# A change to a kernel

A Trainium2 kernel in Tile. Each change is traced through the code before it is run; then its result is given, and at the end why.

## The inputs

From the reference program:

~~~python
kernel_name = 'mk_seq_postln_d2_jaxref_r8_8b5587'
~~~

The reference program's inputs, by name, type and shape:

~~~text
L0_attn_x: float32 [16, 256, 128]
L0_attn_Wq: float32 [128, 128]
L0_attn_Wk: float32 [128, 128]
L0_attn_Wv: float32 [128, 128]
L0_attn_Eq: float32 [129, 8]
L0_attn_Ek: float32 [129, 8]
L0_attn_Ev: float32 [129, 8]
L0_ffn_Wqkv: float32 [6, 128, 3072]
L0_ffn_q_scale: float32 [6, 64]
L0_ffn_k_scale: float32 [6, 64]
L0_ffn_Wo: float32 [6, 1024, 128]
L0_ffn_ln_g: float32 [6, 128]
L0_ffn_ln_b: float32 [6, 128]
L0_ffn_W1: float32 [6, 128, 682]
L0_ffn_b1: float32 [6, 682]
L0_ffn_W2: float32 [6, 341, 128]
L0_ffn_b2: float32 [6, 128]
L1_attn_Wqkv: float32 [128, 384]
L1_attn_bqkv: float32 [384]
L1_attn_Wout: float32 [128, 128]
L1_attn_bout: float32 [128]
L1_ffn_gate_w: float32 [128, 8]
L1_ffn_w1: float32 [8, 128, 64]
L1_ffn_b1: float32 [8, 64]
L1_ffn_w2: float32 [8, 64, 128]
L1_ffn_b2: float32 [8, 128]
~~~

## The kernel

This version passes the check below. Parts that the changes do not touch are left out, as marked.

~~~python
import math
from contextlib import ExitStack
from types import SimpleNamespace
import numpy as np
import concourse.bass as bass
import concourse.tile as tile
from concourse import mybir
from concourse.masks import make_identity
from concourse._compat import with_exitstack
F32 = mybir.dt.float32
AF = mybir.ActivationFunctionType
ALU = mybir.AluOpType
AX = mybir.AxisListType
PSUM = bass.MemoryType.PSUM
DRAM = bass.MemoryType.DRAM
P = 128
NB, S, D = 16, 256, 128
NT = S // P
H, HD = 16, 8
MAXD = 64
NREL = 2 * MAXD + 1
NEXT = 2 * S - 1
NTAB = 2 * P - 4
DEPTH = 6
DH = 64
INNER = H * DH
DI = 341
WIN = 32
QK_SCALE = 8.0
NE, EC = 8, 64
LN_EPS = 1e-5
NEG = -1e30
ENGINES = (
# ... lines 34 to 38 left out
def shape_constants():
# ... lines 40 to 74 left out
    c["hmask"] = np.tile(np.repeat(np.eye(4, dtype=f), HD, axis=0), (4, 1))
# ... lines 76 to 84 left out
    c["lower"] = np.ascontiguousarray(np.tile(low.reshape(1, -1), (P, 1)))
    return {k: np.ascontiguousarray(v, dtype=f) for k, v in c.items()}
def bcast(ap, shape):
    return ap.to_broadcast(list(shape))
@with_exitstack
def transformer_kernel(ctx: ExitStack, tc: tile.TileContext, I, out: bass.AP):
    nc = tc.nc
    V, A, G, T = nc.vector, nc.scalar, nc.gpsimd, nc.tensor
    const = ctx.enter_context(tc.tile_pool(name="const", bufs=1))
    xp = ctx.enter_context(tc.tile_pool(name="xp", bufs=1))
    lnp = ctx.enter_context(tc.tile_pool(name="lnp", bufs=4))
    p2 = ctx.enter_context(tc.tile_pool(name="p2", bufs=2, space=PSUM))
    p1 = ctx.enter_context(tc.tile_pool(name="p1", bufs=4, space=PSUM))
    def big():
        return p2.tile([P, 1024], F32, name="big")
    def small():
        return p1.tile([P, 512], F32, name="small")
    flip = [0]
    def evac(o, i):
        flip[0] += 1
        if flip[0] % 3:
            A.copy(o, i)
        else:
            V.tensor_copy(o, i)
    ident = const.tile([P, P], F32, name="ident")
    make_identity(nc, ident)
    mhalf = const.tile([P, 1], F32, name="mhalf")
    V.memset(mhalf, -0.5)
    xb = [xp.tile([P, NT, D], F32, name=f"xb{b}") for b in range(NB)]
    def inv_sqrt(o, i):
        G.tensor_tensor(o, i, bcast(mhalf, i.shape), ALU.pow)
    def layernorm(o, i):
        st = lnp.tile([P, 6], F32, name="ln_st")
        V.bn_stats(st, i)
        mv = lnp.tile([P, 2], F32, name="ln_mv")
        V.bn_aggr(mv, st)
        ve = lnp.tile([P, 1], F32, name="ln_ve")
        V.tensor_scalar_add(ve, mv[:, 1:2], LN_EPS)
        rs = lnp.tile([P, 1], F32, name="ln_rs")
        inv_sqrt(rs, ve)
        V.tensor_scalar(o, i, mv[:, 0:1], rs, ALU.subtract, ALU.mult)
    def load_weights(i, what):
        if what in "qkv":
            at = "qkv".index(what) * INNER
            t = wq.tile([P, INNER], F32, name=f"w_{what}")
            nc.sync.dma_start(t, I["L0_ffn_Wqkv"][i, :, at : at + INNER])
        elif what == "o":
            t = wq.tile([P, INNER // P, D], F32, name="w_o")
            nc.sync.dma_start(t, I["L0_ffn_Wo"][i].rearrange("(c p) f -> p c f", p=P))
        elif what == "w1":
            t = wp.tile([P, 2 * DI], F32, name="w_1")
            nc.sync.dma_start(t, I["L0_ffn_W1"][i])
        else:
            t = wp.tile([P, 3, D], F32, name="w_2")
# ... lines 139 to 143 left out
    def constants(what):
        t = wq.tile([P, INNER], F32, name=f"w_{what}")
# ... lines 146 to 164 left out
    def in_order(first, engines=ENGINES):
        last = {}
        for ins in list(nc.cur_bb.bb.instructions)[first:]:
            if ins.engine not in engines:
                continue
            if ins.engine in last:
                tc.add_manual_dep(
# ... lines 172 to 179 left out
    env = SimpleNamespace(
        big=big,
        small=small,
        evac=evac,
        ident=ident,
        inv_sqrt=inv_sqrt,
        layernorm=layernorm,
# ... lines 187 to 191 left out
    wp = ctx.enter_context(tc.tile_pool(name="wp", bufs=2))
    wq = ctx.enter_context(tc.tile_pool(name="wq", bufs=1))
    env.after = constants
    with tc.tile_pool(name="xap", bufs=1) as xap:
        xa = [xap.tile([P, NT, D], F32, name=f"xa{b}") for b in range(NB)]
# ... lines 197 to 199 left out
def relative_attention(tc, I, xb, env):
    nc = tc.nc
    V, A, G, T = nc.vector, nc.scalar, nc.gpsimd, nc.tensor
    big, small, ident = env.big, env.small, env.ident
    layernorm = env.layernorm
    scale = 1.0 / HD**0.5
    NU = 8
    C0 = P - 4
    E0 = MAXD - 4
    with ExitStack() as ctx:
        rq3, rk3, rkc3 = [None] * 3, [None] * 3, [None] * 3
        def terms(pool, k):
            rq3[k] = pool.tile([P, H, 2, P], F32, name=f"r_rq{k}")
            rk3[k] = pool.tile([P, H, P], F32, name=f"r_rk{k}")
            rkc3[k] = pool.tile([P, H, P], F32, name=f"r_rkc{k}")
        one = ctx.enter_context(tc.tile_pool(name="r_fst", bufs=1))
        terms(one, 1)
        spots = {n: one.tile([P, H, NT, 2, 4, 4], F32, name=f"r_d{n}") for n in "kq"}
        tq = one.tile([P, NTAB], F32, name="r_tq")
        tk = one.tile([P, NTAB], F32, name="r_tk")
        tqc = [one.tile([P, P - 4], F32, name=f"r_tqc{k}") for k in range(2)]
        tkc = [one.tile([P, P - 4], F32, name=f"r_tkc{k}") for k in range(2)]
        held = ctx.enter_context(tc.tile_pool(name="r_rows", bufs=2, space=DRAM))
        pp = one.tile([P, P], F32, name="r_pp")
        ppc = one.tile([P, MAXD], F32, name="r_ppc")
        w = {n: one.tile([P, D], F32, name=f"r_w{n}") for n in "kq"}
        terms(ctx.enter_context(tc.tile_pool(name="r_snd", bufs=1)), 0)
        one = ctx.enter_context(tc.tile_pool(name="r_one", bufs=1))
        w["v"] = one.tile([P, D], F32, name="r_wv")
        mask4 = one.tile([P, 4], F32, name="r_mask4")
        pick = one.tile([P, 4, P], F32, name="r_pick")
        eqb = one.tile([P, 2], F32, name="r_eqb")
        ekb = one.tile([P, 2], F32, name="r_ekb")
        tv = one.tile([P, P, HD], F32, name="r_tv")
        tvc = one.tile([P, MAXD, HD], F32, name="r_tvc")
        evs = one.tile([P, NT, HD], F32, name="r_evs")
        spread = one.tile([P, 2, NT, H, 32], F32, name="r_spread")
        terms(one, 2)
        fea = ctx.enter_context(tc.tile_pool(name="r_fea", bufs=2))
        def load_x(b):
            nc.sync.dma_start(xb[b], I["L0_attn_x"][b].rearrange("(t p) f -> p t f", p=P))
        def of(three, b, lc):
            return three[lc * (1 + b % 2)]
        st = {b: {} for b in range(NB)}
        def turn(b):
            ps = small()
            for t in range(NT):
                T.transpose(ps[:, t * P : (t + 1) * P], xb[b][:, t, :], ident)
            xT = fea.tile([P, S], F32, name="r_xT")
            A.copy(xT, ps[:, 0:S])
            st[b]["xT"] = xT
        def project(b):
            ps = small()
            for j, n in enumerate("qk"):
                T.matmul(
                    ps[:, j * S : (j + 1) * S], lhsT=w[n], rhs=st[b]["xT"], start=True, stop=True
                )
            q = fea.tile([P, S], F32, name="r_q")
            A.copy(q, ps[:, 0:S])
            k = one.tile([P, S], F32, name="r_k")
# ... lines 260 to 263 left out
        def shift(b):
            q, qe = st[b]["q"], fea.tile([P, S], F32, name="r_qe")
            for t in range(NT):
                L = slice(t * P, (t + 1) * P)
                G.tensor_scalar(qe[:, L], q[:, L], eqb[:, t : t + 1], None, ALU.add)
            st[b]["qe"] = qe
        def spread_k(b, lc):
            ks = one.tile([P, 4, 2, P], F32, name=f"r_ks{lc}")
            k, mc = st[b]["k"], 1 - lc
            m4 = bcast(mask4.unsqueeze(2), (P, 4, P))
            G.tensor_mul(ks[:, :, 0], bcast(k[:, lc * P : (lc + 1) * P].unsqueeze(1), (P, 4, P)), m4)
            ke = one.tile([P, P], F32, name="r_ke")
            G.tensor_scalar(ke, k[:, mc * P : (mc + 1) * P], ekb[:, mc : mc + 1], None, ALU.add)
            G.tensor_mul(ks[:, :, 1], bcast(ke.unsqueeze(1), (P, 4, P)), m4)
            st[b]["ks", lc] = ks
        def project_v(b):
# ... lines 280 to 289 left out
            for t in range(NT):
                i = ps[:, t * P : (t + 1) * P].rearrange("p (a q d) -> p a q d", a=4, q=4)
                for kind in range(2):
# ... lines 293 to 296 left out
                    else:
                        e = evs[:, t].unsqueeze(1).unsqueeze(1)
                        V.tensor_add(o, i, bcast(e, (P, 4, 4, HD)))
        def rows_of(s_, r):
            return r if s_ else r ^ 2
        def rearranged(b, n):
            there(b, n)
            back(b, n)
        def there(b, n):
            f = one.tile([P, 4, NT, 2, 16], F32, name="r_perm")
# ... lines 307 to 311 left out
            o = st[b]["rows", n] = held.tile([4 * HD, H, 64], F32, name=f"r_rows{n}")
# ... lines 313 to 317 left out
        def back(b, n):
            o = st[b].pop(("rows", n))
            for r in range(4):
                nc.sync.dma_start(
                    spots[n][32 * r : 32 * r + 32].rearrange("p h t s g i -> p (h t s g i)"),
                    bass.AP(
                        o.tensor,
                        o.offset + HD * r * H * 64,
                        [[0, 4], [H * 64, HD], [1, H * 64]],
                    ),
                )
        def diagonal(b, n):
            d = spots[n].rearrange("p h t s g i -> p (h t s g) i")
            G.tensor_mul(d, d, bcast(mask4.unsqueeze(1), (P, 256, 4)))
            st[b]["d", n] = spots[n]
        def diagonals(table, d, s_):
            both = big()
            ps = [both[:, 0:512], both[:, 512:1024], small(), small()]
            for g in range(4):
                for c in range(4):
                    r = rows_of(s_, c)
                    o = C0 - 4 * (16 * s_ + 4 * c + g)
                    rows = slice(32 * r, 32 * r + 32)
                    T.matmul(
                        ps[c][:, 128 * g : 128 * g + 128],
                        lhsT=table[rows, o : o + P],
                        rhs=d[rows].rearrange("p h t s g i -> p (h t) s g i")[:, :, s_, g, :],
                        start=True,
                        stop=True,
                    )
            for n, p_ in ((8, both), (4, ps[2]), (4, ps[3])):
                at = 64 * s_ + (0 if n == 8 else 32 if p_ is ps[2] else 48)
                p_ = p_.rearrange("p (g h t i) -> p t g h i", g=n, t=NT, i=4)
                for t in range(NT):
                    yield t, at, n, p_[:, t]
        def corners(tables, d, halves, upper, phase):
            ps = big()
            for g in range(4):
                for x in range(2):
                    at = 8 * phase + 4 * x + g
                    for k in range(2):
                        t, s_ = halves[k]
                        r = rows_of(s_, at // 4)
                        rows = slice(32 * r, 32 * r + 32)
                        o0 = 64 * (k ^ upper)
                        T.matmul(
                            ps[o0 : o0 + 64, 512 * x + 64 * g : 512 * x + 64 * g + 64],
                            lhsT=tables[k][rows, E0 - 4 * at : E0 - 4 * at + 64],
                            rhs=d[rows, :, t, s_, g, :],
                            start=True,
                            stop=True,
                        )
            return ps.rearrange("p (x c) -> p x c", x=2)[:, :, 0:256].rearrange(
                "p x (g h i) -> p x g h i", g=4, i=4
            )
        def rq_half(b, s_):
            for t, m0, n, p_ in diagonals(tq, st[b]["d", "k"], s_):
                o = of(rq3, b, t)[:, :, 0, m0 : m0 + 4 * n]
                A.copy(o.rearrange("p h (g i) -> p g h i", i=4), p_)
        def rq_corners(b, phase):
            ps = corners(tqc, st[b]["d", "k"], ((1, 0), (0, 1)), 1, phase)
            for t in range(NT):
                rows = slice(MAXD * (1 - t), MAXD * (1 - t) + MAXD)
                m0 = MAXD * t + 32 * phase
                A.copy(
                    of(rq3, b, t)[rows, :, 1, m0 : m0 + 32].rearrange(
                        "p h (x g i) -> p x g h i", x=2, i=4
                    ),
                    ps[rows],
                )
        def rk_half(b, s_):
            for t, l0, n, p_ in diagonals(tk, st[b]["d", "q"], s_):
                pc = pp[:, l0 : l0 + 4 * n].rearrange("p (g i) -> p g i", i=4).unsqueeze(2)
                o = of(rk3, b, t)[:, :, l0 : l0 + 4 * n]
                V.tensor_add(
                    o.rearrange("p h (g i) -> p g h i", i=4), p_, bcast(pc, (P, n, H, 4))
                )
        def rk_corners(b, phase):
            ps = corners(tkc, st[b]["d", "q"], ((0, 1), (1, 0)), 0, phase)
            m = slice(32 * phase, 32 * phase + 32)
            pc = ppc[:, m].rearrange("p (x g i) -> p x g i", x=2, i=4).unsqueeze(3)
            for k in range(2):
                rows, l0 = slice(MAXD * k, MAXD * k + MAXD), MAXD * (1 - k) + 32 * phase
                V.tensor_add(
                    of(rkc3, b, k)[rows, :, l0 : l0 + 32].rearrange(
                        "p h (x g i) -> p x g h i", x=2, i=4
                    ),
                    ps[rows],
                    bcast(pc[rows], (MAXD, 2, 4, H, 4)),
                )
        def heads(u):
            lc, ap, x = u // 4, u // 2 % 2, u % 2
            return lc, [8 * ap + 4 * k + 2 * x + j for k in range(2) for j in range(2)]
        def weights(b, u):
            lc, hs = heads(u)
            s_ = st[b]
            if u % 4 == 0:
                st[b, lc] = {"den": two.tile([P, H], F32, name="r_den")}
            L = slice(lc * P, (lc + 1) * P)
            ps = big().rearrange("p (k j o s) -> p k j o s", k=2, j=2, o=2)
            for o in range(2):
                for j, h in enumerate(hs):
                    T.matmul(
                        ps[:, j // 2, j % 2, o],
                        lhsT=of(rkc3 if o else rk3, b, lc)[:, h, :],
                        rhs=ident,
                        is_transpose=True,
                        start=(o == 0 and j % 2 == 0),
                        stop=False,
                    )
            for o in range(2):
                for k in range(2):
                    a, x = hs[2 * k] // 4, hs[2 * k] % 4
                    r = slice(32 * a, 32 * a + 32)
                    T.matmul(
                        ps[:, k, :, o],
                        lhsT=s_["qe" if o else "q"][r, L],
                        rhs=s_["ks", lc][r, x : x + 2, o, :],
                        start=False,
                        stop=(o == 1),
                    )
            lg = thr.tile([P, 4, S], F32, name="r_lg")
            nb = thr.tile([P, 4], F32, name="r_nb")
            for j, h in enumerate(hs):
                V.tensor_tensor_reduce(
                    lg[:, j],
                    ps[:, j // 2, j % 2].rearrange("p o s -> p (o s)"),
                    of(rq3, b, lc)[:, h].rearrange("p o s -> p (o s)"),
                    1.0,
                    3e38,
# ... lines 448 to 452 left out
        def exponentials(b, u):
            lc, hs = heads(u)
            lg, nb = st[b, u, "lg"]
            for j, h in enumerate(hs):
                A.activation(
                    lg[:, j],
                    lg[:, j],
                    AF.Exp,
                    bias=nb[:, j : j + 1],
                    scale=-1.0,
                    accum_out=st[b, lc]["den"][:, h : h + 1],
                )
        def turn_weights(b, u):
            lc, hs = heads(u)
            lg, _ = st.pop((b, u, "lg"))
            if u % 4 == 0:
                st[b, lc]["pT"] = two.tile([P, 2, H, P], F32, name="r_pT")
# ... lines 470 to 481 left out
        def positions(b, lc):
# ... lines 483 to 507 left out
            z = one.tile([P, 8, H, 4], F32, name="r_z")
# ... lines 509 to 514 left out
        def values(b, lc):
# ... lines 516 to 527 left out
            oT = one.tile([P, P], F32, name="r_oT")
# ... lines 529 to 538 left out
            y = two.tile([P, H, HD], F32, name="r_y")
            V.transpose(y.rearrange("p h d -> p (h d)"), pz[:, 0:P])
            rd = two.tile([P, H], F32, name="r_rd")
            V.reciprocal(rd, s_["den"])
            s_.update(oT=oT, y=y, rd=rd)
        def join(b, lc):
            s_ = st[b, lc]
            y, yf = s_["y"], s_["y"].rearrange("p h d -> p (h d)")
            ps = small()
            T.transpose(ps[:, 0:P], s_["oT"], ident)
            V.tensor_add(yf, yf, ps[:, 0:P])
            G.tensor_mul(y, y, bcast(s_["rd"].unsqueeze(2), (P, H, HD)))
            G.tensor_add(yf, yf, xb[b][:, lc, :])
            s_["yf"] = yf
        def statistics(b, lc):
            s_ = st[b, lc]
            s6 = two.tile([P, 6], F32, name="r_st")
            V.bn_stats(s6, s_["yf"])
            mv = two.tile([P, 2], F32, name="r_mv")
            V.bn_aggr(mv, s6)
            rs = two.tile([P, 1], F32, name="r_rs")
            G.tensor_scalar_add(rs, mv[:, 1:2], LN_EPS)
            env.inv_sqrt(rs, rs)
            s_.update(mv=mv, rs=rs)
        def normalise(b, lc):
            s_ = st.pop((b, lc))
            V.tensor_scalar(
                xb[b][:, lc, :], s_["yf"], s_["mv"][:, 0:1], s_["rs"], ALU.subtract, ALU.mult
            )
        UNIT = (weights, exponentials, turn_weights)
        TURNS = (
# ... lines 570 to 637 left out
        N = NB * NU
        def run(at):
            for behind, step, *args in TURNS[at % NU]:
                if step in UNIT:
                    if 0 <= at - behind < N:
                        step(*divmod(at - behind, NU))
                elif 0 <= at // NU - behind < NB:
                    if at // NU - behind or step not in (turn, project, rearranged):
                        step(at // NU - behind, *args)
        with tc.tile_pool(name="r_setup", bufs=1) as su, tc.tile_pool(
            name="r_dram", bufs=1, space=DRAM
        ) as dr:
# ... lines 650 to 655 left out
            for n in "qk":
                e = ext[n] = su.tile([HD, NEXT], F32, name=f"r_ext{n}")
# ... lines 658 to 660 left out
            sel = su.tile([HD, 4, P], F32, name="r_sel")
            nc.sync.dma_start(sel, I["sel"].rearrange("d (g m) -> d g m", g=4))
            ev = I["L0_attn_Ev"]
            evx = dr.tile([NEXT, HD], F32, name="r_evx")
# ... lines 665 to 667 left out
            anti = su.tile([P, P], F32, name="r_anti")
# ... lines 669 to 672 left out
            ones = su.tile([HD, 1], F32, name="r_ones")
# ... lines 674 to 679 left out
            prod = su.tile([HD, NEXT], F32, name="r_prod")
# ... lines 681 to 683 left out
            frow = su.tile([1, NEXT], F32, name="r_frow")
            V.tensor_scalar_mul(frow, ps[0:1, 0:NEXT], -scale)
            fx = dr.tile([1, NEXT], F32, name="r_fx")
            down = su.tile([HD, NEXT], F32, name="r_down")
# ... lines 688 to 690 left out
            def toeplitz(dst, ext, by):
                ps = small()
                for j in range(4):
                    o = S - 1 - C0 - j
                    T.matmul(
                        ps[:, 0:NTAB],
                        lhsT=sel[:, j, :],
                        rhs=ext[:, o : o + NTAB],
                        start=(j == 0),
                        stop=(j == 3),
                    )
                V.tensor_scalar_mul(dst, ps[:, 0:NTAB], by)
# ... lines 703 to 708 left out
            for k in range(2):
                q0, k0 = (0, P) if k == 0 else (P, 0)
                qe, ke = (0, NTAB - 1) if k == 0 else (NTAB - 1, 0)
                V.tensor_scalar_sub(tqc[k], tq[:, q0 : q0 + P - 4], tq[:, qe : qe + 1])
                V.tensor_scalar_sub(tkc[k], tk[:, k0 : k0 + P - 4], tk[:, ke : ke + 1])
            def windows(n, src, d, width, parts):
                t = su.tile([P, width], F32, name=f"r_win{n}")
                for p0, p1, o in parts:
                    nc.sync.dma_start(
                        t[p0:p1],
                        bass.AP(
                            src.tensor, src.offset + d * (o + p0), [[d, p1 - p0], [1, width]]
                        ),
                    )
                return t
            def turned(dst, win, d, width, end):
                for i in range(0, width, 512):
                    n_ = min(512, width - i)
                    ps = small()
                    T.matmul(
                        ps[:, 0:n_], lhsT=anti, rhs=win[:, i : i + n_], start=True, stop=True
                    )
                    if end is None:
                        V.tensor_copy(dst[:, i : i + n_], ps[:, 0:n_])
                    else:
                        V.tensor_sub(
                            dst[:, i : i + n_].rearrange("p (s d) -> p s d", d=d),
                            ps[:, 0:n_].rearrange("p (s d) -> p s d", d=d),
                            bcast(end.unsqueeze(1), (P, n_ // d, d)),
                        )
            whole = ((0, P, P),)
            corner = ((0, MAXD, 2 * P), (MAXD, P, MAXD))
            fe = su.tile([P, 1], F32, name="r_fe")
            ee = su.tile([P, HD], F32, name="r_ee")
            winv = windows("v", evx, HD, P * HD, whole)
            back(0, "k")
            there(0, "q")
            nc.sync.dma_start(fx, frow)
            winvc = windows("vc", evx, HD, MAXD * HD, corner)
            back(0, "q")
            for k in range(2):
                rows, u = slice(MAXD * k, MAXD * k + MAXD), (NEXT - 1) * k
                nc.sync.dma_start(fe[rows], fx[0:1, u : u + 1].rearrange("a b -> (a b)").partition_broadcast(MAXD))
            winp = windows("p", fx, 1, P, whole)
            winpc = windows("pc", fx, 1, MAXD, corner)
            for k in range(2):
                rows, e = slice(MAXD * k, MAXD * k + MAXD), (NREL - 1) * k
                nc.sync.dma_start(ee[rows], ev[e].partition_broadcast(MAXD))
                nc.sync.dma_start(evs[:, 1 - k], ev[e].partition_broadcast(P))
            nc.sync.dma_start(w["v"], I["L0_attn_Wv"])
            load_x(1)
            nc.sync.dma_start(pick, I["pick"].rearrange("p (g m) -> p g m", g=4))
            shift(0)
            for k in range(2):
                G.memset(rq3[k][:, :, 1], 0.0)
            turned(tv.rearrange("p s d -> p (s d)"), winv, HD, P * HD, None)
            for k in range(2):
                V.memset(rkc3[k], 0.0)
            for at in range(-NU, -NU + 6):
                run(at)
            turned(pp, winp, 1, P, None)
            turned(ppc, winpc, 1, MAXD, fe)
            turned(tvc.rearrange("p s d -> p (s d)"), winvc, HD, MAXD * HD, ee)
        two = ctx.enter_context(tc.tile_pool(name="r_two", bufs=2))
        thr = ctx.enter_context(tc.tile_pool(name="r_thr", bufs=3))
        for at in range(-NU + 6, N + NU):
            if at == -NU + 6:
                G.memset(spread, 0.0)
            if at == -1:
                G.memset(rq3[2][:, :, 1], 0.0)
                V.memset(rkc3[2], 0.0)
            if at == 0:
                for b in range(2, NB):
# ... lines 782 to 784 left out
def local_layers(tc, I, xa, xb, env):
    nc = tc.nc
    V, A, G, T = nc.vector, nc.scalar, nc.gpsimd, nc.tensor
    big, small, evac, ident = env.big, env.small, env.evac, env.ident
    HF = DH // 2
    NP = H // 2
    with ExitStack() as octx:
        cst = octx.enter_context(tc.tile_pool(name="w_cst", bufs=1))
        rot = cst.tile([P, 4, NT, DH], F32, name="w_rot")
        sc = {n: cst.tile([P, DEPTH, DH], F32, name=f"w_{n}s") for n in "qk"}
        band = [cst.tile([P, 2 * WIN], F32, name=f"w_band{t}") for t in range(NT)]
        inp = octx.enter_context(tc.tile_pool(name="a_inp", bufs=5))
        def load_rotary():
            nc.sync.dma_start(rot, I["rot"].rearrange("p (a t d) -> p a t d", a=4, t=NT))
            for n in ("q", "k"):
                nc.sync.dma_start(
                    sc[n].rearrange("p i d -> p (i d)"),
                    I[f"L0_ffn_{n}_scale"].rearrange("i d -> (i d)").partition_broadcast(P),
                )
            V.tensor_scalar_mul(rot[:, 0:2], rot[:, 0:2], QK_SCALE)
# ... lines 805 to 819 left out
        one = octx.enter_context(tc.tile_pool(name="a_one", bufs=1))
        two = octx.enter_context(tc.tile_pool(name="a_two", bufs=2))
        thr = octx.enter_context(tc.tile_pool(name="a_thr", bufs=3))
        fou = octx.enter_context(tc.tile_pool(name="a_fou", bufs=4))
        cst = octx.enter_context(tc.tile_pool(name="f_cst", bufs=1))
        b2 = cst.tile([P, DEPTH, D], F32, name="w_b2")
        lng = cst.tile([P, DEPTH], F32, name="w_lng")
        lnb = cst.tile([P, DEPTH], F32, name="w_lnb")
        b1 = cst.tile([P, DEPTH, 2, 3], F32, name="w_b1")
        fone = octx.enter_context(tc.tile_pool(name="f_one", bufs=1))
        ftwo = octx.enter_context(tc.tile_pool(name="f_two", bufs=2))
        ffou = octx.enter_context(tc.tile_pool(name="f_fou", bufs=4))
        NTL = NB * NT
        N = DEPTH * NTL
        weights = [dict() for _ in range(DEPTH)]
        tabs = [None] * DEPTH
        st = [dict() for _ in range(N)]
        x_of, xs_of, kT_of, ffn = {}, {}, {}, {}
        def where(m):
            i, n = divmod(m, NTL)
            return i, n // NT, n % NT
        def source(i, b):
            return (xb if i == 0 else xa)[b]
        def both_tables():
            A.add_instruction(
                mybir.InstLoadActFuncSet(
                    name=nc.get_next_instruction_name(),
                    engine=mybir.EngineType.Activation,
                    ins=[],
                    outs=[],
                    act_func_set_id=6,
                )
            )
        def power(v, y):
            A.activation(y, v, AF.Ln)
            A.activation(y, y, AF.Exp, scale=-0.5)
            G.tensor_mul(v, v, y)
            G.tensor_mul(v, v, y)
            G.tensor_scalar(v, v, -0.5, 1.5, ALU.mult, ALU.add)
            G.tensor_mul(y, v, y)
        def shifted(src, pool, name):
            xt = pool.tile([P, NT, D], F32, name=name)
            hf = D // 2
            nc.sync.dma_start(xt[:, :, 0:hf], src[:, :, 0:hf])
            nc.sync.dma_start(xt[1:P, :, hf:D], src[0 : P - 1, :, hf:D])
            nc.sync.dma_start(xt[0:1, 1, hf:D], src[P - 1 : P, 0, hf:D])
            G.memset(xt[0:1, 0, hf:D], 0.0)
            return xt
        def tables(i):
            tabs[i] = {}
            for n, at in (("q", 0), ("k", 2)):
                s_ = sc[n][:, i, :]
                ta = two.tile([P, NT, DH], F32, name=f"a_ta{n}")
                tb = two.tile([P, NT, DH], F32, name=f"a_tb{n}")
# ... lines 874 to 881 left out
        def fetch(m):
            i, b, t = where(m)
            if t == 0:
                x_of[i, b] = [shifted(source(i, b), inp, "a_xt")]
        def inputs(m):
            i, b, t = where(m)
            if t == 0:
# ... lines 889 to 891 left out
                xs = two.tile([P, NT, P], F32, name="a_xs")
# ... lines 893 to 897 left out
                xm = fou.tile([P, NT, D], F32, name="a_xm")
# ... lines 899 to 902 left out
        def fold(m):
# ... lines 904 to 908 left out
            if part == 0:
                wvT = one.tile([P, NP, P], F32, name="a_wvT")
# ... lines 911 to 916 left out
                w["vT"], w["vo"] = wvT, ftwo.tile([P, NP, 2, D], F32, name="a_vo")
# ... lines 918 to 936 left out
        def ahead(m, what):
            i, n = divmod(m, NTL)
            if n == NTL - 1 and i + 1 < DEPTH:
                for x in what:
                    weights[i + 1][x] = env.load_weights(i + 1, x)
            elif n == NTL - 1 and what == "k":
                env.after("k")
        def project(m, j):
# ... lines 945 to 956 left out
            u = two.tile([P, H, DH], F32, name=f"a_u{j}")
            r = one.tile([P, H, DH], F32, name=f"a_r{j}")
            sq = one.tile([P, H, DH], F32, name=f"a_sq{j}")
# ... lines 960 to 972 left out
        def lengths(m):
            ss = two.tile([P, 2, H], F32, name="a_ss")
            for j in range(2):
                V.tensor_reduce(ss[:, j], st[m]["sq", j], AX.X, ALU.add)
            st[m]["ss"] = ss
        def normalise(m):
            ss = st[m]["ss"]
            G.tensor_scalar_max(ss, ss, 1e-24)
            y = two.tile([P, 2, H], F32, name="a_y")
            power(ss, y)
            for j in range(2):
                u = st[m]["u", j]
                G.tensor_mul(u, u, bcast(y[:, j].unsqueeze(2), (P, H, DH)))
        def turn(m, j):
            i, b, t = where(m)
            if j == 0:
                dst = two.tile([P, NP, P], F32, name="a_qT")
                st[m]["qT"] = dst
            else:
                if t == 0:
                    kT_of[i, b] = two.tile([P, NP, WIN + S], F32, name="a_kT")
# ... lines 994 to 1002 left out
        def logits(m):
# ... lines 1004 to 1017 left out
            pr = two.tile([P, H, DH], F32, name="a_pr")
# ... lines 1019 to 1023 left out
            nb = two.tile([P, H], F32, name="a_nb")
            V.tensor_reduce(nb, pr, AX.X, ALU.max, negate=True)
            den = two.tile([P, H], F32, name="a_den")
            st[m].update(pr=pr, nb=nb, den=den)
        def exponentials(m, h0, h1):
            s_ = st[m]
            for h in range(h0, h1):
                A.activation(
                    s_["pr"][:, h],
                    s_["pr"][:, h],
                    AF.Exp,
                    bias=s_["nb"][:, h : h + 1],
                    accum_out=s_["den"][:, h : h + 1],
                )
        def sums(m):
            s_ = st[m]
            rd = two.tile([P, H], F32, name="a_rd")
            V.reciprocal(rd, s_["den"])
            G.tensor_mul(s_["pr"], s_["pr"], bcast(rd.unsqueeze(2), (P, H, DH)))
        def turn_weights(m):
            pT = two.tile([P, H, 2, WIN], F32, name="a_pT")
            V.transpose(
                pT.rearrange("p h o q -> p (h o q)"), st[m]["pr"].rearrange("p h k -> p (h k)")
            )
            st[m]["pT"] = pT
        def gather(m):
# ... lines 1050 to 1064 left out
            g = ftwo.tile([P, H, P], F32, name="a_g")
# ... lines 1066 to 1094 left out
        def group(step):
            def of(m):
                i, n = divmod(m, NTL)
                if n % 4 == 3:
                    step(i, n // 4)
            return of
        W = 2 * S
        def f_stats(i, g):
            f = ffn[i, 2 * g]
            tiles = [ffn[i, 2 * g + k // NT]["x"][:, k % NT, :] for k in range(2 * NT)]
            mv = ftwo.tile([P, 2 * NT, 2], F32, name="f_mv")
            for k, x in enumerate(tiles):
                s6 = ftwo.tile([P, 6], F32, name="f_st")
                V.bn_stats(s6, x)
                V.bn_aggr(mv[:, k], s6)
            ve = ftwo.tile([P, 2 * NT], F32, name="f_ve")
            G.tensor_scalar_add(ve, mv[:, :, 1], LN_EPS)
            f.update(tiles=tiles, mv=mv, ve=ve)
        def f_power(i, g):
            f = ffn[i, 2 * g]
            rs = ftwo.tile([P, 2 * NT], F32, name="f_rs")
            power(f["ve"], rs)
            f["rs"] = rs
        def f_scale(i, g):
            f = ffn[i, 2 * g]
            for k, x in enumerate(f["tiles"]):
                V.tensor_scalar(
                    x, x, f["mv"][:, k, 0:1], f["rs"][:, k : k + 1], ALU.subtract, ALU.mult
                )
        def f_turn(i, g):
            f = ffn[i, 2 * g]
            ps = small()
            for k, x in enumerate(f["tiles"]):
                T.transpose(ps[:, k * P : (k + 1) * P], x, ident)
            xn = ftwo.tile([P, W], F32, name="f_xn")
            A.activation(xn, ps, AF.Identity, bias=lnb[:, i : i + 1], scale=lng[:, i : i + 1])
            f["xn"] = xn
        def f_gate(i, g):
            f, w = ffn[i, 2 * g], weights[i]
            hT = fone.tile([P, 3, W], F32, name="f_hT")
# ... lines 1135 to 1175 left out
        def f_sum(i, g):
            f = ffn[i, 2 * g]
            f["xw"] = []
            for k in range(2):
                xw = ftwo.tile([P, NT, D], F32, name="f_xw")
                G.tensor_add(xw, xa[2 * g + k], bcast(b2[:, i].unsqueeze(1), (P, NT, D)))
                f["xw"].append(xw)
        def f_add(i, g):
            ps = ffn[i, 2 * g]["ps"]
            for k, xw in enumerate(ffn[i, 2 * g]["xw"]):
                x = xa[2 * g + k]
                V.tensor_add(x, ps[:, k * S : (k + 1) * S].rearrange("p (t d) -> p t d", t=NT), xw)
            del ffn[i, 2 * g], ffn[i, 2 * g + 1]
        STEPS = (
# ... lines 1190 to 1231 left out
        for at in range(N + 9):
# ... lines 1233 to 1236 left out
def causal_attention(tc, I, xa, xb, env):
    nc = tc.nc
    V, A, G, T = nc.vector, nc.scalar, nc.gpsimd, nc.tensor
    big, small, evac, ident = env.big, env.small, env.evac, env.ident
    scale = 1.0 / math.sqrt(HD)
    NU = 8
    with ExitStack() as ctx:
        cst = ctx.enter_context(tc.tile_pool(name="c_cst", bufs=1))
        two = ctx.enter_context(tc.tile_pool(name="c_two", bufs=2))
        fou = ctx.enter_context(tc.tile_pool(name="c_fou", bufs=4))
# ... lines 1247 to 1250 left out
        spread = [cst.tile([P, NT, H, 32], F32, name=f"c_spread{k}") for k in range(3)]
        st = {}
        def first_of(b):
            return small() if b else big()
        def join(b):
            y = two.tile([P, NT, D], F32, name="c_y0")
            G.tensor_add(y, xb[b], xa[b])
            st[b] = {"y": y}
        def statistics(y, n):
            mv = two.tile([P, n, 2], F32, name=f"c_mv{n}")
            for t in range(n):
                s6 = fou.tile([P, 6], F32, name="c_st")
                V.bn_stats(s6, y[:, t])
                V.bn_aggr(mv[:, t], s6)
            rs = two.tile([P, n], F32, name=f"c_rs{n}")
            G.tensor_scalar_add(rs, mv[:, :, 1], LN_EPS)
            env.inv_sqrt(rs, rs)
            return mv, rs
        def normalised(o, y, mv, rs, t):
            V.tensor_scalar(o, y, mv[:, t, 0:1], rs[:, t : t + 1], ALU.subtract, ALU.mult)
        def norm(b):
            st[b]["mv"] = statistics(st[b]["y"], NT)
        def scaled(b):
            for t in range(NT):
                normalised(xb[b][:, t, :], st[b]["y"][:, t, :], *st[b]["mv"], t)
        def turn(b):
            ps = first_of(b)
            for t in range(NT):
                T.transpose(ps[:, t * P : (t + 1) * P], xb[b][:, t, :], ident)
            xT = two.tile([P, S], F32, name="c_xT")
            A.copy(xT, ps[:, 0:S])
            st[b]["xT"] = xT
        def project(b):
# ... lines 1284 to 1292 left out
            q = two.tile([P, S], F32, name="c_q")
            A.activation(q, ps[:, 0:S], AF.Identity, bias=bias[:, 0:1])
            k = two.tile([P, S], F32, name="c_k")
            A.activation(k, ps[:, S : 2 * S], AF.Identity, bias=bias[:, 1:2], scale=-scale)
            ks = two.tile([P, 4, S], F32, name="c_ks")
# ... lines 1298 to 1323 left out
        def heads(u):
            lc, ap, x = u // 4, u // 2 % 2, u % 2
            return lc, [8 * ap + 4 * k + 2 * x + j for k in range(2) for j in range(2)]
        def weights(b, u):
            lc, hs = heads(u)
            if u % 4 == 0:
                st[b, lc] = {"den": two.tile([P, H], F32, name="c_den")}
# ... lines 1331 to 1341 left out
            lg = fou.tile([P, 4, S], F32, name="c_lg")
            nb = fou.tile([P, 4], F32, name="c_nb")
# ... lines 1344 to 1355 left out
        def exponentials(b, u):
            lc, hs = heads(u)
            lg, nb = st[b, u, "lg"]
            for j, h in enumerate(hs):
                A.activation(
                    lg[:, j],
                    lg[:, j],
                    AF.Exp,
                    bias=nb[:, j : j + 1],
                    scale=-1.0,
                    accum_out=st[b, lc]["den"][:, h : h + 1],
                )
        def turn_weights(b, u):
            lc, hs = heads(u)
            lg, _ = st.pop((b, u, "lg"))
            if u % 4 == 0:
                st[b, lc]["pT"] = two.tile([P, NT, H, P], F32, name="c_pT")
# ... lines 1373 to 1384 left out
        def values(b, lc):
# ... lines 1386 to 1397 left out
            rd = two.tile([P, H], F32, name="c_rd")
            V.reciprocal(rd, s_["den"])
            rr = two.tile([P, H, HD], F32, name="c_rr")
            G.tensor_copy(rr, bcast(rd.unsqueeze(2), (P, H, HD)))
            s_.update(po=po, rr=rr.rearrange("p h d -> p (h d)"))
        def divide(b, lc):
            s_ = st[b, lc]
            pr = small()
            T.transpose(pr[:, 0:P], s_["rr"], ident)
            rT = two.tile([P, P], F32, name="c_rT")
            A.copy(rT, pr[:, 0:P])
            oT = two.tile([P, P], F32, name="c_oT")
            V.tensor_mul(oT, s_["po"][:, 0:P], rT)
            s_["oT"] = oT
            xw = two.tile([P, D], F32, name="c_xw")
            G.tensor_add(xw, xb[b][:, lc, :], bo)
            s_["xw"] = xw
        def output(b, lc):
            s_ = st[b, lc]
            ps = small()
            T.matmul(ps[:, 0:D], lhsT=s_["oT"], rhs=wout, start=True, stop=True)
            y = two.tile([P, 1, D], F32, name="c_y1")
            V.tensor_add(y[:, 0], ps[:, 0:D], s_["xw"])
            s_["y"] = y
        def measure(b, lc):
            st[b, lc]["mv"] = statistics(st[b, lc]["y"], 1)
        def close(b, lc):
            s_ = st.pop((b, lc))
            normalised(xa[b][:, lc, :], s_["y"][:, 0], *s_["mv"], 0)
        UNIT = (weights, exponentials, turn_weights)
        TURNS = (
# ... lines 1429 to 1486 left out
        N = NB * NU
        def run(at):
            for behind, step, *args in TURNS[at % NU]:
                if step in UNIT:
                    if 0 <= at - behind < N:
                        step(*divmod(at - behind, NU))
                elif 0 <= at // NU - behind < NB:
                    step(at // NU - behind, *args)
# ... lines 1495 to 1497 left out
        for at in range(2, N + NU):
            run(at)
        env.in_order(first)
def experts(tc, I, xa, out, env):
    nc = tc.nc
    V, A, G, T = nc.vector, nc.scalar, nc.gpsimd, nc.tensor
    big, small, ident = env.big, env.small, env.ident
    NC = NE // 2
    NG = NB // 2
    NK = 2 * NT
    W = 2 * S
    NH = 4
    KH = NH * NK
    with ExitStack() as ctx:
        cst = ctx.enter_context(tc.tile_pool(name="e_cst", bufs=1))
        two = ctx.enter_context(tc.tile_pool(name="e_two", bufs=2))
        thr = ctx.enter_context(tc.tile_pool(name="e_thr", bufs=3))
        glp = ctx.enter_context(tc.tile_pool(name="e_glp", bufs=4))
        gw = cst.tile([P, NE], F32, name="e_gw")
        nc.sync.dma_start(gw, I["L1_ffn_gate_w"])
        w1 = cst.tile([P, NE, EC], F32, name="e_w1")
        nc.sync.dma_start(w1, I["L1_ffn_w1"].rearrange("e d h -> d e h"))
        w2 = cst.tile([P, NC, D], F32, name="e_w2")
        nc.sync.dma_start(w2, I["L1_ffn_w2"].rearrange("(c e) h d -> (e h) c d", e=2))
        b1 = cst.tile([P, NC], F32, name="e_b1")
        with nc.allow_non_contiguous_dma(reason="small vectors, one element per partition"):
            nc.sync.dma_start(b1, I["L1_ffn_b1"].rearrange("(c e) h -> (e h) c", e=2))
        esel = cst.tile([P, P], F32, name="e_esel")
        nc.sync.dma_start(esel, I["esel"])
        lower = cst.tile([P, NE, NE], F32, name="e_lower")
        nc.sync.dma_start(lower, I["lower"].rearrange("p (a b) -> p a b", a=NE))
        b2 = cst.tile([P, D], F32, name="e_b2")
# ... lines 1530 to 1532 left out
        wide = [cst.tile([P, KH, NC, 32], F32, name=f"e_wide{h}") for h in range(2)]
        for w in wide:
            G.memset(w, 0.0)
        st = [{} for _ in range(NG)]
        gates = {}
        def tiles(g):
            return [xa[2 * g + k // NT][:, k % NT, :] for k in range(NK)]
        def turn(g):
            ps = small()
            for k, x in enumerate(tiles(g)):
                T.transpose(ps[:, k * P : (k + 1) * P], x, ident)
            xT = cst.tile([P, W], F32, name=f"e_xT{g}")
            if g in (1, 3):
                V.tensor_copy(xT, ps)
            else:
                A.copy(xT, ps)
            st[g]["xT"] = xT
        def score(h):
# ... lines 1551 to 1561 left out
            mx = two.tile([P, KH], F32, name="e_mx")
            V.tensor_reduce(mx, s, AX.X, ALU.max)
            gt = two.tile([P, KH, NE], F32, name="e_gt")
# ... lines 1565 to 1567 left out
        def choose(h):
            gt = gates[h]
            sm = two.tile([P, KH], F32, name="e_sm")
# ... lines 1571 to 1575 left out
            gr = cst.tile([P, KH, NE, NE], F32, name="e_gr")
            eq = cst.tile([P, KH, NE, NE], F32, name="e_eq")
# ... lines 1578 to 1581 left out
            wt = two.tile([P, KH, NE], F32, name="e_wt")
# ... lines 1583 to 1591 left out
        def first(g):
            gl = glp.tile([P, NC, W], F32, name="e_gl")
# ... lines 1594 to 1604 left out
        def turn_gates(g):
            ps = small()
            for k in range(NK):
                w = wide[g // NH][:, (g % NH) * NK + k].rearrange("p c r -> p (c r)")
                T.transpose(ps[:, k * P : (k + 1) * P], w, ident)
            wT = two.tile([P, W], F32, name="e_wT")
            A.copy(wT, ps)
            st[g]["wT"] = wT
        def weigh(g):
            wT, gl = st[g]["wT"], st[g]["gl"]
            hT = two.tile([P, NC, W], F32, name="e_hT")
            pair = [big().rearrange("p (c t) -> p c t", c=2) for _ in range(2)]
            for c in range(NC):
                r = slice(32 * c, 32 * c + 32)
                T.matmul(pair[c // 2][:, c % 2], lhsT=esel[r], rhs=wT[r], start=True, stop=True)
            for c in (0, 2):
                V.tensor_mul(hT[:, c : c + 2], pair[c // 2], gl[:, c : c + 2])
            st[g]["hT"] = hT
# ... lines 1623 to 1640 left out
        def moments(y):
            n = y.shape[1]
            mv = two.tile([P, n, 2], F32, name=f"e_mv{n}")
            for k in range(n):
                s6 = thr.tile([P, 6], F32, name="e_st")
                V.bn_stats(s6, y[:, k])
                V.bn_aggr(mv[:, k], s6)
            rs = two.tile([P, n], F32, name=f"e_rs{n}")
            G.tensor_scalar_add(rs, mv[:, :, 1], LN_EPS)
            env.inv_sqrt(rs, rs)
            return mv, rs
        def added(y, g, j):
            V.tensor_add(
                y,
                st[g]["po"][:, j * S : (j + 1) * S].rearrange("p (t f) -> p t f", t=NT),
                xa[2 * g + j],
            )
        def store(g, j, o):
            nc.sync.dma_start(out[2 * g + j].rearrange("(t p) f -> p t f", t=NT), o)
        def measure(g):
            y = two.tile([P, NK, D], F32, name="e_y")
            for j in range(2):
                added(y[:, NT * j : NT * (j + 1)], g, j)
            mv, rs = moments(y)
            nm = two.tile([P, NK], F32, name="e_nm")
            G.tensor_mul(nm, mv[:, :, 0], rs)
            G.tensor_scalar_mul(nm, nm, -1.0)
            st[g].update(y=y, rs=rs, nm=nm)
        def close(g, j):
            y = two.tile([P, NT, D], F32, name="e_yh")
            added(y, g, j)
            mv, rs = moments(y)
            for t in range(NT):
                V.tensor_scalar(
                    y[:, t], y[:, t], mv[:, t, 0:1], rs[:, t : t + 1], ALU.subtract, ALU.mult
                )
            store(g, j, y)
        def finish(g):
            o = two.tile([P, NK, D], F32, name="e_o")
# ... lines 1680 to 1713 left out
_INS = [
# ... lines 1715 to 1720 left out
_OUT = ((NB, S, D), "float32")
def kernel(**inputs):
# ... lines 1723 to 1728 left out
    for name, a in given.items():
        arrays[f"in_{name}_dram"] = a
        args[name] = nc.dram_tensor(
# ... lines 1732 to 1734 left out
    out = nc.dram_tensor(
# ... lines 1736 to 1742 left out
~~~

## The check

Each version is built for the chip and then run in the instruction-level simulator with its race detector on. The run must end, and the outputs must be finite and agree with the reference within bounds. A version can fail by a data race, a semaphore race, a deadlock, NaN or inf, wrong values, a read of memory that it has not written, or a refusal by the build. The simulator fills memory that was never written with NaN and refuses most reads of bytes that still belong to an earlier tile. Tile gives a tile its slot at its first write; tiles of one tag take their slots in the order in which the code first writes them, while other ready work may be reordered; a deadlock over slots is found when the kernel is built. The race detector takes semaphore waits and drains, with what follows from them, as order. Queue order serves between TensorE's matmuls and transposes, except in the row-tile case below; on another engine it does not order a compute instruction's write after an earlier compute instruction's read, whatever the distance. It also counts as data races, when nothing orders them, two engines on one PSUM bank and 32-partition quadrant, reads included; two matmuls from different row tiles of one tiling mode into one bank and quadrant; and two Pool instructions in which different Q7 cores both read or both write the same 16 partitions, the cores being counted from each operand's start partition. A wait on an engine's compute instruction covers its earlier compute instructions. Most reads of SBUF or PSUM bytes last written under another tensor's name are refused, padding included.

## Change 1, to the kernel above

~~~diff
--- before.py
+++ after.py
@@ -211,7 +211,7 @@
         def terms(pool, k):
             rq3[k] = pool.tile([P, H, 2, P], F32, name=f"r_rq{k}")
             rk3[k] = pool.tile([P, H, P], F32, name=f"r_rk{k}")
-            rkc3[k] = pool.tile([P, H, P], F32, name=f"r_rkc{k}")
+            rkc3[k] = pool.tile([P, H // 2, P], F32, name=f"r_rkc{k}")
         one = ctx.enter_context(tc.tile_pool(name="r_fst", bufs=1))
         terms(one, 1)
         spots = {n: one.tile([P, H, NT, 2, 4, 4], F32, name=f"r_d{n}") for n in "kq"}
@@ -221,7 +221,7 @@
         tkc = [one.tile([P, P - 4], F32, name=f"r_tkc{k}") for k in range(2)]
         held = ctx.enter_context(tc.tile_pool(name="r_rows", bufs=2, space=DRAM))
         pp = one.tile([P, P], F32, name="r_pp")
-        ppc = one.tile([P, MAXD], F32, name="r_ppc")
+        ppc = one.tile([P, 2, MAXD], F32, name="r_ppc")
         w = {n: one.tile([P, D], F32, name=f"r_w{n}") for n in "kq"}
         terms(ctx.enter_context(tc.tile_pool(name="r_snd", bufs=1)), 0)
         one = ctx.enter_context(tc.tile_pool(name="r_one", bufs=1))
@@ -350,7 +350,7 @@
                 p_ = p_.rearrange("p (g h t i) -> p t g h i", g=n, t=NT, i=4)
                 for t in range(NT):
                     yield t, at, n, p_[:, t]
-        def corners(tables, d, halves, upper, phase):
+        def corners(tables, d, halves, phase):
             ps = big()
             for g in range(4):
                 for x in range(2):
@@ -359,7 +359,7 @@
                         t, s_ = halves[k]
                         r = rows_of(s_, at // 4)
                         rows = slice(32 * r, 32 * r + 32)
-                        o0 = 64 * (k ^ upper)
+                        o0 = 64 * (1 - k)
                         T.matmul(
                             ps[o0 : o0 + 64, 512 * x + 64 * g : 512 * x + 64 * g + 64],
                             lhsT=tables[k][rows, E0 - 4 * at : E0 - 4 * at + 64],
@@ -375,7 +375,7 @@
                 o = of(rq3, b, t)[:, :, 0, m0 : m0 + 4 * n]
                 A.copy(o.rearrange("p h (g i) -> p g h i", i=4), p_)
         def rq_corners(b, phase):
-            ps = corners(tqc, st[b]["d", "k"], ((1, 0), (0, 1)), 1, phase)
+            ps = corners(tqc, st[b]["d", "k"], ((1, 0), (0, 1)), phase)
             for t in range(NT):
                 rows = slice(MAXD * (1 - t), MAXD * (1 - t) + MAXD)
                 m0 = MAXD * t + 32 * phase
@@ -393,17 +393,35 @@
                     o.rearrange("p h (g i) -> p g h i", i=4), p_, bcast(pc, (P, n, H, 4))
                 )
         def rk_corners(b, phase):
-            ps = corners(tkc, st[b]["d", "q"], ((0, 1), (1, 0)), 0, phase)
+            ps = big()
+            d = st[b]["d", "q"].rearrange("p (h e) t s g i -> p e h t s g i", e=2)
+            for g in range(4):
+                for x in range(2):
+                    at = 8 * phase + 4 * x + g
+                    for k in range(2):
+                        r = rows_of(1 - k, at // 4)
+                        rows = slice(32 * r, 32 * r + 32)
+                        o = 512 * x + 256 * k + 32 * g
+                        for e in range(2):
+                            T.matmul(
+                                ps[64 * e : 64 * e + 64, o : o + 32],
+                                lhsT=tkc[k][rows, E0 - 4 * at : E0 - 4 * at + 64],
+                                rhs=d[rows, e, :, k, 1 - k, g, :],
+                                start=True,
+                                stop=True,
+                            )
             m = slice(32 * phase, 32 * phase + 32)
-            pc = ppc[:, m].rearrange("p (x g i) -> p x g i", x=2, i=4).unsqueeze(3)
             for k in range(2):
-                rows, l0 = slice(MAXD * k, MAXD * k + MAXD), MAXD * (1 - k) + 32 * phase
+                pc = ppc[:, k, m].rearrange("p (x g i) -> p x g i", x=2, i=4).unsqueeze(3)
+                l0 = MAXD * (1 - k) + 32 * phase
                 V.tensor_add(
-                    of(rkc3, b, k)[rows, :, l0 : l0 + 32].rearrange(
+                    of(rkc3, b, k)[:, :, l0 : l0 + 32].rearrange(
                         "p h (x g i) -> p x g h i", x=2, i=4
                     ),
-                    ps[rows],
-                    bcast(pc[rows], (MAXD, 2, 4, H, 4)),
+                    ps.rearrange("p (x k c) -> p x k c", x=2, k=2)[:, :, k, 0:128].rearrange(
+                        "p x (g h i) -> p x g h i", g=4, i=4
+                    ),
+                    bcast(pc, (P, 2, 4, H // 2, 4)),
                 )
         def heads(u):
             lc, ap, x = u // 4, u // 2 % 2, u % 2
@@ -415,16 +433,24 @@
                 st[b, lc] = {"den": two.tile([P, H], F32, name="r_den")}
             L = slice(lc * P, (lc + 1) * P)
             ps = big().rearrange("p (k j o s) -> p k j o s", k=2, j=2, o=2)
-            for o in range(2):
-                for j, h in enumerate(hs):
-                    T.matmul(
-                        ps[:, j // 2, j % 2, o],
-                        lhsT=of(rkc3 if o else rk3, b, lc)[:, h, :],
-                        rhs=ident,
-                        is_transpose=True,
-                        start=(o == 0 and j % 2 == 0),
-                        stop=False,
-                    )
+            for j, h in enumerate(hs):
+                T.matmul(
+                    ps[:, j // 2, j % 2, 0],
+                    lhsT=of(rk3, b, lc)[:, h, :],
+                    rhs=ident,
+                    is_transpose=True,
+                    start=(j % 2 == 0),
+                    stop=False,
+                )
+            for k in range(2):
+                T.matmul(
+                    ps[:, k, :, 1, MAXD * lc : MAXD * lc + MAXD],
+                    lhsT=of(rkc3, b, lc)[:, hs[2 * k] // 2, :],
+                    rhs=ident,
+                    is_transpose=True,
+                    start=False,
+                    stop=False,
+                )
             for o in range(2):
                 for k in range(2):
                     a, x = hs[2 * k] // 4, hs[2 * k] % 4
@@ -738,7 +764,7 @@
                         )
             whole = ((0, P, P),)
             corner = ((0, MAXD, 2 * P), (MAXD, P, MAXD))
-            fe = su.tile([P, 1], F32, name="r_fe")
+            fe = su.tile([P, 2], F32, name="r_fe")
             ee = su.tile([P, HD], F32, name="r_ee")
             winv = windows("v", evx, HD, P * HD, whole)
             back(0, "k")
@@ -747,10 +773,13 @@
             winvc = windows("vc", evx, HD, MAXD * HD, corner)
             back(0, "q")
             for k in range(2):
-                rows, u = slice(MAXD * k, MAXD * k + MAXD), (NEXT - 1) * k
-                nc.sync.dma_start(fe[rows], fx[0:1, u : u + 1].rearrange("a b -> (a b)").partition_broadcast(MAXD))
+                u = (NEXT - 1) * k
+                nc.sync.dma_start(fe[:, k : k + 1], fx[0:1, u : u + 1].rearrange("a b -> (a b)").partition_broadcast(P))
             winp = windows("p", fx, 1, P, whole)
-            winpc = windows("pc", fx, 1, MAXD, corner)
+            winpc = [
+                windows(f"pc{k}", fx, 1, MAXD, ((0, MAXD, o), (MAXD, P, o - MAXD)))
+                for k, o in enumerate((P, 2 * P))
+            ]
             for k in range(2):
                 rows, e = slice(MAXD * k, MAXD * k + MAXD), (NREL - 1) * k
                 nc.sync.dma_start(ee[rows], ev[e].partition_broadcast(MAXD))
@@ -767,7 +796,8 @@
             for at in range(-NU, -NU + 6):
                 run(at)
             turned(pp, winp, 1, P, None)
-            turned(ppc, winpc, 1, MAXD, fe)
+            for k in range(2):
+                turned(ppc[:, k], winpc[k], 1, MAXD, fe[:, k : k + 1])
             turned(tvc.rearrange("p s d -> p (s d)"), winvc, HD, MAXD * HD, ee)
         two = ctx.enter_context(tc.tile_pool(name="r_two", bufs=2))
         thr = ctx.enter_context(tc.tile_pool(name="r_thr", bufs=3))
~~~

### Trace

1. The hunks, in order.
- `rkc3[k]` shrinks from [128,16,128] to [128,8,128], tags `r_rkc0..2`.
- `ppc` grows from [128,64] to [128,2,64].
- `corners` loses `upper`; `o0` becomes `64 * (1 - k)`; `rq_corners` drops the argument.
- `rk_corners` gets its own matmul loop into one `big()` tile (2 banks), output partitions by head parity `e`, columns `512*x + 256*k + 32*g`; the two adds cover 128 partitions.
- `weights`: the four `rkc3` transposes become two, each writing `ps[:, k, :, 1, 64*lc : 64*lc+64]`.
- `fe` becomes [128,2]; `winpc` becomes two tiles, `r_winpc0` and `r_winpc1`; `turned` runs once per `k` into `ppc[:, k]`.

2. `corners`. Its one remaining caller passed `upper = 1`, and `k ^ 1` equals `1 - k` for k = 0, 1. With halves ((1,0),(0,1)), k=0 uses row tile `(at//4) ^ 2` and k=1 uses `at//4`. Both write bank x, but at partitions 64:128 and 0:64, so each quadrant of a bank sees a single row tile.

3. `rk_corners`, bounds and shapes. E0 = 60 and `tkc[k]` is 124 wide. At at=0 `lhsT` takes columns 60:124, at at=7 32:96, at at=15 0:64, all inside. `lhsT` is [32,64], so K=32 and M=64. `rhs=d[rows, e, :, k, 1 - k, g, :]` is [32,8,4], 32 moving columns, matching the output [64,32]. The last output offset is 512+256+96 = 864, ending at 896, inside the second bank. Operands are SBUF, the output fp32 PSUM. Every matmul has `start=True, stop=True`, so clearing a bank's bits harms no open sum.

4. `rk_corners`, row tiles. Do two row tiles now meet in one bank and quadrant? `r = rows_of(1 - k, at // 4)` with `return r if s_ else r ^ 2`, and `at // 4 = 2*phase + x`, since g < 4.
- phase 0, g=0, x=0, k=0: r=0, rows 0:32, columns 0:32 of the tile's first bank; e=0 writes partitions 0:64, e=1 writes 64:128.
- Same trip, k=1: r=2, rows 64:96, columns 256:288 of the same bank; again partitions 0:64 and 64:128.
- x=1: r=1 at columns 512:544, r=3 at columns 768:800, both in the second bank.
- phase 0, g=2, x=0: r=0 at 64:96, r=2 at 320:352.
- phase 1, g=3, x=1: r=3 at 608:640, r=1 at 864:896.

The bank is chosen by x alone, because 256*k + 32*g + 32 is at most 384. The partitions are chosen by e alone. So k, which picks the row tile, no longer picks either. In the removed call, `o0 = 64 * (k ^ upper)` with upper 0 put k=0 on quadrants 0 and 1 and k=1 on quadrants 2 and 3; that separation is gone.

5. Is the pair ordered by anything else? All these matmuls are 32-row by 64-column tiles, one tiling mode. The check says queue order serves between TensorE instructions except across row tiles, and counts two row tiles in one bank and quadrant as a race. The Trainium skill, PSUM — Partial Sum Buffer, states that different row tiles cannot use one bank at the same time, that software has to synchronise them, and that such writes raised the collision error when measured. Disjoint columns do not help. Tile gives two TensorE writes of one PSUM tile queue order only. The k=1 matmul may wait on the VectorE write of `tkc[1]`, but that write was made in setup and follows from no matmul of this loop. No instruction of another engine stands between the k=0 and k=1 matmuls, and the adds come after the whole loop. The pair (k=0, e=0) and (k=1, e=0) is therefore unordered in quadrants 0 and 1, on every call.

6. The adds. `ps.rearrange("p (x k c) ...", x=2, k=2)[:, :, k, 0:128]` reads columns 512x+256k up to +128, which g=0..3 filled on all 128 partitions. No unwritten PSUM is read. The shape (2,4,8,4) agrees with the output and with `bcast(pc, (P, 2, 4, H // 2, 4))`. One PSUM input per VectorE instruction is legal. `l0` is 64 or 96 for k=0 and 0 or 32 for k=1; the other 64 columns keep the zeros of `V.memset(rkc3[k], 0.0)`, which covers the whole smaller tile.

7. `weights`, layout. With h = 8ap+4k+2x+j, `hs[2 * k] // 2` = 4ap+2k+x, from 0 to 7, and parity e = j. The transpose turns partitions (e, m) into 128 columns, laid out as j by 64. Those land at `64*lc`, where the old rows `MAXD * k` landed after their transpose. Heads and columns agree. The Trainium skill does not say whether the builder takes a [128,2,64] output for a transpose, so a refusal there stays a possibility without evidence.

8. `weights`, written-bits. Are the now untouched o=1 columns read stale? `start=(j % 2 == 0)` clears the bits of bank 0 at j=0 and bank 1 at j=2, over all quadrants. By the same PSUM page a matmul without the first flag overwrites where the bit is clear, and an fp32 transpose sets its bits. By that page, on the chip, the later `ps[:, k, :, o]` matmul adds onto the 64 transposed columns and overwrites the other 64, which there equals adding to the former zeros. All 256 columns per head are written before `tensor_tensor_reduce`. Row tile `a` is one value per bank k.

9. `winpc`, `fe`, `ppc`. Partition p reads offset o+p. For k=0: 128+p below 64, 64+p above, so both halves read 128..191, the old upper half. For k=1: 256+p and 192+p, both 256..319, the old lower half. The highest element is 319+63 = 382 < 511. The lines filling `anti` and the `TURNS` table are left out. If `anti` reverses partitions, row m and row 64+m of `ppc[:, 0]` both start at 191-m, as old rows 0:64 did, and `ppc[:, 1]` at 319-m. `fe[:, k]` is written on 128 partitions from u = 0 and 510 before `turned` reads it. Each new window has its own tag in a bufs=1 pool, so no slot wait arises. The extra `small()` is released by its own subtract.

10. Space. The three `rkc3` tiles free 4 KiB per partition each; `ppc` and the extra window add 256 bytes each. The total falls.

11. Weighing. Indices and first reads close in steps 6 to 9. A build refusal of the strided transpose output would come earlier but rests on nothing printed. The row-tile conflict of steps 4 and 5 is certain on every schedule and is met at the first `rk_corners` call. The forecast is a data race on the `big` PSUM tile, row tiles r and r^2 writing one bank and quadrant.

Verdict before the run: it fails with a data race (chance of passing: 4 in 100).

### Result

The version failed with a data race.

~~~text
PsumBankConflict: PSUM bank conflict (core 0): PE WRITE(big_414) and the earlier PE WRITE(big_414) both use PSUM bank 2, partitions 0-31, and nothing orders them: the earlier instruction is PE instruction #100 and engine PE is only synchronized with PE instructions through #81. PSUM collision: two Tensor Engine matmuls from different row tiles (stationary operands at SBUF partitions 64 and 0, tiling mode 32x64) write the same PSUM bank quadrant (partitions 0-63 and 0-63) without ordering. The PE array runs different row tiles of one tiling mode concurrently; on trn2 this is NRT error 1004 (PSUM_COLLISION) at 4 or more fp32 columns per matmul and silently wrong sums at 1-2 columns.
Prior Instruction I-415 :  PE Matmult wait:S[DVE_49]>=29 out=[dt.float32@big_414_set:[[1024, 64], [1, 32]]] in=[dt.float32@r_dq_100_set+65552:[[1024, 32], [128, 8], [1, 4]], dt.float32@r_tkc0_105_set+7964:[[124, 32], [1, 64]]] start_tensor_calc=True stop_tensor_calc=True tile_size=(32, 64) tile_position=(64, 0) 
Current Instruction I-417 :  PE Matmult out=[dt.float32@big_414_set+256:[[1024, 64], [1, 32]]] in=[dt.float32@r_dq_100_set+32:[[1024, 32], [128, 8], [1, 4]], dt.float32@r_tkc1_106_set+28:[[124, 32], [1, 64]]] start_tensor_calc=True stop_tensor_calc=True tile_size=(32, 64) tile_position=(0, 0) 
~~~

## Why change 1 failed

Another version passed the same check. Against the failing version (the hunks that bear on the fault; 6 others are left out):

~~~diff
--- before.py
+++ after.py
@@ -350,7 +350,7 @@
                 p_ = p_.rearrange("p (g h t i) -> p t g h i", g=n, t=NT, i=4)
                 for t in range(NT):
                     yield t, at, n, p_[:, t]
-        def corners(tables, d, halves, phase):
+        def corners(tables, d, halves, upper, phase):
             ps = big()
             for g in range(4):
                 for x in range(2):
@@ -359,7 +359,7 @@
                         t, s_ = halves[k]
                         r = rows_of(s_, at // 4)
                         rows = slice(32 * r, 32 * r + 32)
-                        o0 = 64 * (1 - k)
+                        o0 = 64 * (k ^ upper)
                         T.matmul(
                             ps[o0 : o0 + 64, 512 * x + 64 * g : 512 * x + 64 * g + 64],
                             lhsT=tables[k][rows, E0 - 4 * at : E0 - 4 * at + 64],
@@ -375,7 +375,7 @@
                 o = of(rq3, b, t)[:, :, 0, m0 : m0 + 4 * n]
                 A.copy(o.rearrange("p h (g i) -> p g h i", i=4), p_)
         def rq_corners(b, phase):
-            ps = corners(tqc, st[b]["d", "k"], ((1, 0), (0, 1)), phase)
+            ps = corners(tqc, st[b]["d", "k"], ((1, 0), (0, 1)), 1, phase)
             for t in range(NT):
                 rows = slice(MAXD * (1 - t), MAXD * (1 - t) + MAXD)
                 m0 = MAXD * t + 32 * phase
@@ -393,36 +393,19 @@
                     o.rearrange("p h (g i) -> p g h i", i=4), p_, bcast(pc, (P, n, H, 4))
                 )
         def rk_corners(b, phase):
-            ps = big()
-            d = st[b]["d", "q"].rearrange("p (h e) t s g i -> p e h t s g i", e=2)
-            for g in range(4):
-                for x in range(2):
-                    at = 8 * phase + 4 * x + g
-                    for k in range(2):
-                        r = rows_of(1 - k, at // 4)
-                        rows = slice(32 * r, 32 * r + 32)
-                        o = 512 * x + 256 * k + 32 * g
-                        for e in range(2):
-                            T.matmul(
-                                ps[64 * e : 64 * e + 64, o : o + 32],
-                                lhsT=tkc[k][rows, E0 - 4 * at : E0 - 4 * at + 64],
-                                rhs=d[rows, e, :, k, 1 - k, g, :],
-                                start=True,
-                                stop=True,
-                            )
+            ps = corners(tkc, st[b]["d", "q"], ((0, 1), (1, 0)), 0, phase)
             m = slice(32 * phase, 32 * phase + 32)
+            pc = ppc[:, m].rearrange("p (x g i) -> p x g i", x=2, i=4).unsqueeze(3)
             for k in range(2):
-                pc = ppc[:, k, m].rearrange("p (x g i) -> p x g i", x=2, i=4).unsqueeze(3)
-                l0 = MAXD * (1 - k) + 32 * phase
-                V.tensor_add(
-                    of(rkc3, b, k)[:, :, l0 : l0 + 32].rearrange(
-                        "p h (x g i) -> p x g h i", x=2, i=4
-                    ),
-                    ps.rearrange("p (x k c) -> p x k c", x=2, k=2)[:, :, k, 0:128].rearrange(
-                        "p x (g h i) -> p x g h i", g=4, i=4
-                    ),
-                    bcast(pc, (P, 2, 4, H // 2, 4)),
-                )
+                rows, l0 = slice(MAXD * k, MAXD * k + MAXD), MAXD * (1 - k) + 32 * phase
+                for e in range(2):
+                    V.tensor_add(
+                        of(rkc3, b, k)[MAXD * e : MAXD * e + MAXD, :, l0 : l0 + 32].rearrange(
+                            "p h (x g i) -> p x g h i", x=2, i=4
+                        ),
+                        ps[rows].rearrange("p x g (h e) i -> p e x g h i", e=2)[:, e],
+                        bcast(pc[rows], (MAXD, 2, 4, H // 2, 4)),
+                    )
         def heads(u):
             lc, ap, x = u // 4, u // 2 % 2, u % 2
             return lc, [8 * ap + 4 * k + 2 * x + j for k in range(2) for j in range(2)]
~~~

The new loop in `rk_corners` picks the row tile by `r = rows_of(1 - k, at // 4)`, the bank by `x` alone (`o = 512 * x + 256 * k + 32 * g`, where 256*k + 32*g + 32 is at most 384) and the partitions by `e` alone. So k=0 and k=1, row tiles r and r^2, write one bank on partitions 0-63.

The printed operands fix the trip. I-415 reads `r_tkc0` at +7964 = 64*124 + 28, and I-417 reads `r_tkc1` at +28 and writes at +256. Column 28 = 60 - 4*8 gives at=8: phase 1, g=0, x=0, row tiles at partitions 64 and 0. Only queue order lies between them.

The rule stands in the message and in the Trainium skill, PSUM — Partial Sum Buffer: different row tiles of one tiling mode cannot use one bank and quadrant at once, and software must synchronise them.

The repair returns to `corners(tkc, st[b]["d", "q"], ((0, 1), (1, 0)), 0, phase)`, where `o0 = 64 * (k ^ upper)` gives each row tile its own two quadrants, which also protected the first kernel. The split by parity moves into the VectorE adds. This removes the shared bank and quadrant, a cure for the reported fault. A chip would be harmed: these matmuls write 32 columns, and the error was measured from 4 up.

The trace in hindsight. Steps 4 and 5 decided it: the bank follows x, the partitions follow e, the row tile follows k. 

The message names the at=8 trip, phase 1 with g=0 and x=0, not the phase 0 trip that step 4 ran first; the order of calls lies in the left-out `TURNS`.

The doubt of step 7 is settled: the build took the strided transpose output, since the run reached the simulator. Step 8's overwrite of cleared columns is not run to a result in what is printed: the failing run ended at the race, and the `weights` lines of the passing version are not shown. Step 9 rested on a guess about `anti`, whose lines are left out; its two windows are likewise not run to a result.

To carry over. When a change remaps the PSUM outputs of small-K matmuls, list for each trip the row tile, the bank and the quadrant. Within one tiling mode, unless a wait or an explicit drain stands between the writes, the index that picks the row tile must also pick a different bank or quadrant; different columns of one bank do not separate the writes.
